# A change to a kernel

A Trainium2 kernel in raw Bass. Each change is traced through the code before it is run; then its result is given, and at the end why.

## The inputs

From the reference program:

~~~python
kernel_name = 'mk_dlrm_tower_d1_rec_r8_99ea77'
~~~

The reference program's inputs, by name, type and shape:

~~~text
r_dense_features: float32 [512, 128]
ids: int32 [512, 26]
tbl_0: float32 [1250, 128]
tbl_1: float32 [12500, 128]
tbl_2: float32 [1000, 128]
tbl_3: float32 [1000, 128]
tbl_4: float32 [1000, 128]
tbl_5: float32 [1250, 128]
tbl_6: float32 [12500, 128]
tbl_7: float32 [125000, 128]
tbl_8: float32 [12500, 128]
tbl_9: float32 [1000, 128]
tbl_10: float32 [1000, 128]
tbl_11: float32 [1250, 128]
tbl_12: float32 [12500, 128]
tbl_13: float32 [12500, 128]
tbl_14: float32 [1250, 128]
tbl_15: float32 [1250, 128]
tbl_16: float32 [1250, 128]
tbl_17: float32 [1000, 128]
tbl_18: float32 [1000, 128]
tbl_19: float32 [1250, 128]
tbl_20: float32 [1000, 128]
tbl_21: float32 [12500, 128]
tbl_22: float32 [1000, 128]
tbl_23: float32 [1250, 128]
tbl_24: float32 [1250, 128]
tbl_25: float32 [1250, 128]
W_top1: float32 [607, 512]
b_top1: float32 [512]
W_top2: float32 [512, 256]
b_top2: float32 [256]
W_top3: float32 [256, 1]
~~~

## The kernel

This version passes the check below.

~~~python
import concourse.bass as bass
from concourse import mybir
from contextlib import ExitStack
P = 128
B, D = 512, 128
TABLES = 26
F = TABLES + 1
TILES = B // P
S, Q = 4, 32
BLOCK = 32
PER_DMA = P // BLOCK
BLOCKS = B // BLOCK
R = P // BLOCK
E = Q // R
ONEHOT = [2, 3, 4, 9, 10, 17, 18]
NOH = len(ONEHOT)
MIXED = 20
OH_ROWS, OH_CHUNKS = 1000, 8
OH_K = OH_ROWS // OH_CHUNKS
GATHERED = [t for t in range(TABLES) if t not in ONEHOT]
NGA = len(GATHERED)
NWIDE = NGA % PER_DMA
GATHERED.remove(MIXED)
GATHERED.insert(NWIDE - 1, MIXED)
LOOKUPS = ONEHOT + [MIXED]
MIXED_TILE = TILES // 2
SLOTS = [t + 1 for t in ONEHOT] + [0] + [t + 1 for t in GATHERED]
DENSE_SLOT = NOH
DMAS = NGA // PER_DMA
TILE_DMAS = NWIDE + R * DMAS
WIDE_SLOT = DENSE_SLOT + 1
GATHER_SLOT = WIDE_SLOT + NWIDE
PARTS = [(0, DMAS - 1), (DMAS - 1, DMAS)]
ROW_BUFS, WIDE_BUFS = R, 2
FP = 32
STATIONARY = (S - 1) * FP + F
G1 = F - 1
PAIRS = F * (F - 1) // 2
PAIR_CHUNKS = 3
PC = PAIRS // PAIR_CHUNKS
H1, H2 = 512, 256
M1, M2 = H1 // P, H2 // P
BANK = 512
QB = BANK // (S * G1)
BANKS = E // QB
WARM_UP = 9
RAW_BUFS, PART_BUFS = 3, 3
OH_BUFS, OH_BUFS_A = 10, 2
ACT_CHUNK = OH_CHUNKS - 1
HALF = OH_CHUNKS // 2
PACK = 5
STARTS = range(1, F - 1, PACK)
def rectangle(a):
    return [(f, g) for g in range(a, min(a + PACK, F)) for f in range(a)]
def diagonal(n):
    return [(a + i, a + i + n) for a in STARTS for i in range(PACK - n)]
PACKED = {}
ORDER = []
for part, members in ([(("rectangle", a), rectangle(a)) for a in (*STARTS, F - 1)]
                      + [(("diagonal", n), diagonal(n)) for n in range(1, PACK)]):
    PACKED[part] = len(ORDER)
    ORDER += members
assert len(ORDER) == len(set(ORDER)) == PAIRS
LATE = 14
assert (NOH, NWIDE, R, TILES) == (7, 3, 4, 4)
def wide_tables(t):
    return NWIDE if t < MIXED_TILE else NWIDE - 1
def lookup_rows(i):
    return slice(0 if i < NOH else MIXED_TILE * P, B)
def tower(nc, ids_gather, ids_oh, dense, tables, gather_tables, w1_dense, w1_pairs, b1, w2, b2, w3, y):
    f32, f32r, i32 = mybir.dt.float32, mybir.dt.float32r, mybir.dt.int32
    ALU, ACT = mybir.AluOpType, mybir.ActivationFunctionType
    with ExitStack() as ctx:
        def sb(name, shape, dt=f32):
            return ctx.enter_context(nc.sbuf_tensor(name, shape, dt))
        def sem(name):
            return ctx.enter_context(nc.semaphore(name))
        ids_sb = sb("ids_sb", [P, TILES + 1, TILE_DMAS], i32)
        index = sb("index", [P, TILES * TILE_DMAS], i32)
        ids_rep = sb("ids_rep", [P, NOH + 1, B], i32)
        dense_sb = sb("dense_sb", [P, TILES, D])
        wide = sb("wide", [P, WIDE_BUFS, NWIDE, D])
        rows = sb("rows", [P, ROW_BUFS, DMAS, D])
        feat = sb("feat", [P, TILES, Q, S, FP])
        ident = sb("ident", [P, P])
        row_no_i = sb("row_no_i", [P, OH_CHUNKS], i32)
        row_no = sb("row_no", [P, OH_CHUNKS])
        minus_row_no = sb("minus_row_no", [P, 1])
        distance = sb("distance", [P, B])
        raw = sb("raw", [P, RAW_BUFS, OH_CHUNKS, D])
        hi = sb("hi", [P, PART_BUFS, OH_CHUNKS, D], f32r)
        lo = sb("lo", [P, PART_BUFS, OH_CHUNKS, D], f32r)
        onehot = sb("onehot", [P, OH_BUFS, B], f32r)
        onehot_a = sb("onehot_a", [P, OH_BUFS_A, B], f32r)
        gram = sb("gram", [P, 2, Q, G1])
        turned = sb("turned", [P, G1, Q])
        packed = sb("packed", [P, PAIRS])
        pairsT = sb("pairsT", [PC, PAIR_CHUNKS, P])
        w1_dense_sb = sb("w1_dense_sb", [P, 2, H1])
        w1_dense_sum = sb("w1_dense_sum", [P, H1])
        w1_pairs_sb = sb("w1_pairs_sb", [PC, PAIR_CHUNKS, H1])
        w2_sb = sb("w2_sb", [P, M1, H2])
        w3_sb = sb("w3_sb", [P, M2])
        b1_sb = sb("b1_sb", [P, M1])
        b2_sb = sb("b2_sb", [P, M2])
        h1 = sb("h1", [P, M1, P])
        h2 = sb("h2", [P, M2, P])
        y_sb = sb("y_sb", [1, B])
        ps = ctx.enter_context(nc.psum_tensor("ps", [P, 8, BANK], f32))
        ps_feat = [ps[:, 0], ps[:, 1]]
        ps_gram = [ps[:, 2:4], ps[:, 4:6]]
        ps_zt = ps[:, 6]
        ps_mlp = ps[:, 7]
        ps_lookup = [ps[:, 4 + i % 2] for i in range(NOH)] + [ps_mlp]
        h1_sums = [[(ps_mlp, ps_zt)[m // (M1 // 2)][:, m % (M1 // 2) * P:(m % (M1 // 2) + 1) * P] for m in range(M1)]
                   for t in range(TILES - 1)]
        h1_sums.append([bank[:, 0:P] for bank in (*ps_feat, ps_gram[1][:, 0], ps_gram[1][:, 1])])
        ps_h2b = [ps_zt if t != TILES - 2 else ps_gram[0][:, 1] for t in range(TILES)]
        ps_y = [ps_mlp if t != TILES - 2 else ps_gram[0][:, 0] for t in range(TILES)]
        ids_landed, ids_oh_landed = sem("ids_landed"), [sem(f"ids_oh_landed{i}") for i in range(NOH + 1)]
        dense_landed, w1_landed, w23_landed = sem("dense_landed"), sem("w1_landed"), sem("w23_landed")
        raw_landed = [[sem(f"raw_landed{i}_{half}") for half in range(2)] for i in range(RAW_BUFS)]
        rows_landed = [[sem(f"rows_landed{i}_{j}") for j in range(len(PARTS))] for i in range(ROW_BUFS)]
        wide_landed = [sem(f"wide_landed{i}") for i in range(WIDE_BUFS)]
        ident_ready, pad_ready = sem("ident_ready"), sem("pad_ready")
        row_no_i_ready, row_no_ready, minus_row_no_ready = (sem("row_no_i_ready"), sem("row_no_ready"),
                                                            sem("minus_row_no_ready"))
        gram_pad_ready = sem("gram_pad_ready")
        index_ready, dense_weights_ready = sem("index_ready"), sem("dense_weights_ready")
        hi_ready, lo_ready, onehot_used = sem("hi_ready"), sem("lo_ready"), sem("onehot_used")
        onehot_ready, distance_ready, onehot_a_ready = sem("onehot_ready"), sem("distance_ready"), sem("onehot_a_ready")
        lookup_out, dense_done, dense_out = sem("lookup_out"), sem("dense_done"), sem("dense_out")
        wide_done, wide_out, feat_done, feat_out = sem("wide_done"), sem("wide_out"), sem("feat_done"), sem("feat_out")
        gram_done, gram_out_v, gram_out_a = sem("gram_done"), sem("gram_out_v"), sem("gram_out_a")
        turned_ready, packed_v, packed_a = sem("turned_ready"), sem("packed_v"), sem("packed_a")
        zt_done, zt_out = sem("zt_done"), sem("zt_out")
        h1a_done, h1b_done, h1a_out, h1b_out = sem("h1a_done"), sem("h1b_done"), sem("h1a_out"), sem("h1b_out")
        h2a_done, h2b_done, h2a_out, h2b_out = sem("h2a_done"), sem("h2b_done"), sem("h2a_out"), sem("h2b_out")
        y_done, y_out, y_stored = sem("y_done"), sem("y_out"), sem("y_stored")
        def slot_of_all_rows(slot):
            return feat[:, :, :, :, slot].rearrange("d t (r e) s -> d (t r) s e", e=E)
        def pads(t0, t1):
            return feat[:, t0:t1, :, :, F:FP].rearrange("d t q s f -> d (t q s) f")
        def band(s):
            return F if s == S - 1 else Q
        def product_block(r, s, banks):
            products = ps_gram[r % 2][:, :, 0:QB * S * G1].rearrange("p k (i s g) -> p k i s g", s=S, g=G1)
            return products[s * Q:s * Q + band(s), banks, :, s, :]
        def gram_block(t, r, s, banks):
            return gram[s * Q:s * Q + band(s), t % 2, r * E:(r + 1) * E, :].rearrange(
                "p (k i) g -> p k i g", i=QB)[:, banks]
        def evacuations(t, r):
            if t * R + r == BLOCKS - 1:
                return [slice(k, k + 1) for k in range(BANKS)]
            return [slice(0, BANKS)]
        block = ctx.enter_context(nc.Block())
        @block.gpsimd
        def _(pool):
            pool.iota(row_no_i[:, :], pattern=[[1, OH_CHUNKS]], base=0,
                      channel_multiplier=OH_CHUNKS).then_inc(row_no_i_ready, 1)
            pool.memset(ident[:, :], 0.0).then_inc(ident_ready, 1)
            pool.wait_ge(ident_ready, 1)
            pool.affine_select(out=ident[:, :], in_=ident[:, :], compare_op=ALU.not_equal, fill=1.0, base=0,
                               pattern=[[-1, P]], channel_multiplier=1).then_inc(ident_ready, 1)
            pool.memset(pads(0, TILES // 2), 0.0).then_inc(pad_ready, 1)
            pool.wait_ge(index_ready, 1)
            def gather(out, t, n):
                return pool.indirect_dma_start(
                    out=out, out_offset=None, in_=gather_tables,
                    in_offset=bass.IndirectOffsetOnAxis(ap=index[:, t * TILE_DMAS + n:t * TILE_DMAS + n + 1], axis=0))
            def gather_tile(t):
                if t >= WIDE_BUFS:
                    pool.wait_ge(wide_done, t - WIDE_BUFS + 1)
                for m in range(wide_tables(t)):
                    gather(wide[:, t % WIDE_BUFS, m, :], t, m).then_inc(wide_landed[t % WIDE_BUFS], 16)
                for slot in range(R):
                    if t:
                        pool.wait_ge(feat_done, (t - 1) * R * len(PARTS) + (slot + 1) * len(PARTS))
                    for j, (a, b) in enumerate(PARTS):
                        for m in range(a, b):
                            gather(rows[:, slot, m, :], t, NWIDE + slot * DMAS + m).then_inc(rows_landed[slot][j], 16)
            for t in range(TILES):
                gather_tile(t)
        @block.sync
        def _(sp):
            sp.dma_start(ids_sb[:, :, :], ids_gather).then_inc(ids_landed, 16)
            def load_ids(i):
                sp.dma_start(ids_rep[:, i, :], ids_oh[i, :].partition_broadcast(P)).then_inc(ids_oh_landed[i], 16)
            def load_table(i):
                src = tables[LOOKUPS[i]].rearrange("(p c) d -> p c d", c=OH_CHUNKS)
                for half in range(2):
                    c = half * HALF
                    for a, b in ((0, 112), (112, OH_K)):
                        sp.dma_start(raw[a:b, i % RAW_BUFS, c:c + HALF],
                                     src[a:b, c:c + HALF]).then_inc(raw_landed[i % RAW_BUFS][half], 16)
            load_ids(0)
            load_table(0)
            load_ids(1)
            load_table(1)
            load_ids(2)
            sp.dma_start(dense_sb[:, :, :], dense.rearrange("(t p) d -> p t d", p=P)).then_inc(dense_landed, 16)
            load_table(2)
            for i in range(RAW_BUFS, NOH + 1):
                load_ids(i)
                sp.wait_ge(lo_ready, 2 * (i - RAW_BUFS + 1))
                load_table(i)
            sp.dma_start(w1_dense_sb[:, :, :], w1_dense.rearrange("(k p) n -> p k n", p=P)).then_inc(w1_landed, 16)
            sp.dma_start(w1_pairs_sb[:, :, :], w1_pairs.rearrange("(k p) n -> p k n", p=PC)).then_inc(w1_landed, 16)
            sp.dma_start(b1_sb[:, :], b1).then_inc(w1_landed, 16)
            sp.dma_start(w2_sb[:, :, :], w2.rearrange("(k p) n -> p k n", p=P)).then_inc(w23_landed, 16)
            sp.dma_start(w3_sb[:, :], w3).then_inc(w23_landed, 16)
            sp.dma_start(b2_sb[:, :], b2).then_inc(w23_landed, 16)
            sp.wait_ge(y_out, TILES)
            sp.dma_start(y.rearrange("b o -> o b"), y_sb[:, :]).then_inc(y_stored, 16)
            sp.wait_ge(y_stored, 16)
        @block.scalar
        def _(act):
            def high_part(i):
                if i >= PART_BUFS:
                    act.wait_ge(onehot_used, OH_CHUNKS * (i - PART_BUFS + 1))
                for half in range(2):
                    c = half * HALF
                    act.wait_ge(raw_landed[i % RAW_BUFS][half], 32 * (i // RAW_BUFS + 1))
                    nc.scalar.activation(hi[0:OH_K, i % PART_BUFS, c:c + HALF], raw[0:OH_K, i % RAW_BUFS, c:c + HALF],
                                         ACT.Copy).then_inc(hi_ready, 1)
            def lookup_evacuate(i):
                act.wait_ge(onehot_used, OH_CHUNKS * (i + 1))
                slot, first = (i, 0) if i < NOH else (WIDE_SLOT + NWIDE - 1, MIXED_TILE * R)
                for a, b in ((0, R), (R, BLOCKS)) if i == NOH - 1 else ((first, BLOCKS),):
                    nc.scalar.activation(
                        slot_of_all_rows(slot)[:, a:b],
                        ps_lookup[i][:, (a - first) * BLOCK:(b - first) * BLOCK]
                        .rearrange("d (k s e) -> d k s e", s=S, e=E), ACT.Copy).then_inc(lookup_out, 1)
            def dense_evacuate():
                act.wait_ge(dense_done, 1)
                nc.scalar.activation(
                    slot_of_all_rows(DENSE_SLOT),
                    ps_zt[:, :].rearrange("d (k s e) -> d k s e", s=S, e=E), ACT.Copy).then_inc(dense_out, 1)
            def one_hot(i):
                if i == 0:
                    act.wait_ge(minus_row_no_ready, 1)
                act.wait_ge(ids_oh_landed[i], 16)
                if i >= OH_BUFS_A:
                    act.wait_ge(onehot_used, OH_CHUNKS * (i - OH_BUFS_A + 1))
                if i:
                    act.wait_ge(onehot_a_ready, i)
                batch = lookup_rows(i)
                nc.scalar.activation(distance[0:OH_K, batch], ids_rep[0:OH_K, i, batch], ACT.Abs,
                                     bias=minus_row_no[0:OH_K, :]).then_inc(distance_ready, 1)
                act.wait_ge(distance_ready, i + 1)
                nc.scalar.activation(onehot_a[0:OH_K, i % OH_BUFS_A, batch], distance[0:OH_K, batch], ACT.Relu, bias=1.0,
                                     scale=-1.0).then_inc(onehot_a_ready, 1)
            def wide_evacuate(t):
                act.wait_ge(wide_done, t + 1)
                for m in range(wide_tables(t)):
                    last = nc.scalar.activation(
                        slot_of_all_rows(WIDE_SLOT + m)[:, t * R:(t + 1) * R],
                        ps_feat[0][:, m * P:(m + 1) * P].rearrange("d (r s e) -> d r s e", s=S, e=E), ACT.Copy)
                last.then_inc(wide_out, 1)
            def feat_evacuate(k):
                t, r = divmod(k, R)
                for j, (a, b) in enumerate(PARTS):
                    act.wait_ge(feat_done, k * len(PARTS) + j + 1)
                    first = GATHER_SLOT + a * PER_DMA
                    nc.scalar.activation(
                        feat[:, t, r * E:(r + 1) * E, :, first:first + (b - a) * PER_DMA].rearrange("d e s f -> d f s e"),
                        ps_feat[j][:, 0:(b - a) * P].rearrange("d (f s e) -> d f s e", s=S, e=E),
                        ACT.Copy).then_inc(feat_out, 1)
            def gram_evacuate(t, r):
                if t >= 2:
                    act.wait_ge(turned_ready, 2 * (t - 1))
                for banks in evacuations(t, r):
                    act.wait_ge(gram_done, (t * R + r) * BANKS + banks.stop)
                    for s in range(S // 2):
                        last = nc.scalar.activation(gram_block(t, r, s, banks), product_block(r, s, banks), ACT.Copy)
                last.then_inc(gram_out_a, 1)
            def pack_rectangles(starts):
                for a in starts:
                    n = min(PACK, F - a)
                    at = PACKED["rectangle", a]
                    step = nc.scalar.activation(packed[:, at:at + n * a].rearrange("p (g f) -> p g f", f=a),
                                                turned[:, a - 1:a - 1 + n, 0:a], ACT.Copy)
                return step
            def pack_tile(t):
                act.wait_ge(turned_ready, 2 * t + 1)
                if t:
                    act.wait_ge(zt_done, t)
                pack_rectangles([a for a in (*STARTS, F - 1) if a >= LATE])
                act.wait_ge(turned_ready, 2 * t + 2)
                pack_rectangles([a for a in STARTS if a < LATE]).then_inc(packed_a, 1)
            def h1_first_half(t):
                act.wait_ge(h1a_done, t + 1)
                if t == 0:
                    act.wait_ge(w1_landed, 48)
                for m in range(M1 // 2):
                    last = nc.scalar.activation(h1[:, m, :], h1_sums[t][m], ACT.Relu,
                                                bias=b1_sb[:, m:m + 1])
                last.then_inc(h1a_out, 1)
            def h2_first_half(t):
                act.wait_ge(h2a_done, t + 1)
                if t == 0:
                    act.wait_ge(w23_landed, 48)
                nc.scalar.activation(h2[:, 0, :], ps_mlp[:, 0:P], ACT.Relu, bias=b2_sb[:, 0:1]).then_inc(h2a_out, 1)
            high_part(0)
            one_hot(0)
            high_part(1)
            for i in range(NOH):
                one_hot(i + 1)
                if i + 2 <= NOH:
                    high_part(i + 2)
                lookup_evacuate(i)
                if i == 0:
                    dense_evacuate()
                elif i == 2:
                    wide_evacuate(0)
                elif i > 2:
                    feat_evacuate(i - 3)
            gram_evacuate(0, 0)
            wide_evacuate(1)
            gram_evacuate(0, 1)
            feat_evacuate(R)
            lookup_evacuate(NOH)
            gram_evacuate(0, 2)
            feat_evacuate(R + 1)
            gram_evacuate(0, 3)
            pack_tile(0)
            gram_evacuate(1, 0)
            gram_evacuate(1, 1)
            feat_evacuate(R + 2)
            h1_first_half(0)
            feat_evacuate(R + 3)
            h2_first_half(0)
            wide_evacuate(2)
            gram_evacuate(1, 2)
            feat_evacuate(2 * R)
            gram_evacuate(1, 3)
            feat_evacuate(2 * R + 1)
            pack_tile(1)
            gram_evacuate(2, 0)
            gram_evacuate(2, 1)
            feat_evacuate(2 * R + 2)
            h1_first_half(1)
            feat_evacuate(2 * R + 3)
            h2_first_half(1)
            wide_evacuate(3)
            gram_evacuate(2, 2)
            feat_evacuate(3 * R)
            gram_evacuate(2, 3)
            pack_tile(2)
            feat_evacuate(3 * R + 1)
            gram_evacuate(3, 0)
            gram_evacuate(3, 1)
            h1_first_half(2)
            feat_evacuate(3 * R + 2)
            feat_evacuate(3 * R + 3)
            gram_evacuate(3, 2)
            gram_evacuate(3, 3)
            pack_tile(3)
            h2_first_half(2)
            h1_first_half(3)
            h2_first_half(3)
        @block.vector
        def _(dve):
            def low_part(i, half):
                dve.wait_ge(hi_ready, 2 * i + half + 1)
                if i >= PART_BUFS:
                    dve.wait_ge(onehot_used, OH_CHUNKS * (i - PART_BUFS + 1))
                c = half * HALF
                nc.vector.tensor_tensor(lo[0:OH_K, i % PART_BUFS, c:c + HALF], raw[0:OH_K, i % RAW_BUFS, c:c + HALF],
                                        hi[0:OH_K, i % PART_BUFS, c:c + HALF].bitcast(f32),
                                        ALU.subtract).then_inc(lo_ready, 1)
            def one_hots(i, c0, c1):
                if c0 == 0:
                    dve.wait_ge(ids_oh_landed[i], 16)
                for c in range(c0, c1):
                    n = i * ACT_CHUNK + c
                    if n >= OH_BUFS:
                        old_i, old_c = divmod(n - OH_BUFS, ACT_CHUNK)
                        dve.wait_ge(onehot_used, old_i * OH_CHUNKS + old_c + 1)
                    batch = lookup_rows(i)
                    nc.vector.tensor_scalar(onehot[0:OH_K, n % OH_BUFS, batch], ids_rep[0:OH_K, i, batch],
                                            row_no[0:OH_K, c:c + 1], None, ALU.is_equal).then_inc(onehot_ready, 1)
            def gram_evacuate(t, r):
                for banks in evacuations(t, r):
                    dve.wait_ge(gram_done, (t * R + r) * BANKS + banks.stop)
                    for s in range(S // 2, S):
                        last = nc.vector.tensor_copy(gram_block(t, r, s, banks), product_block(r, s, banks))
                last.then_inc(gram_out_v, 1)
            def turn(t):
                dve.wait_ge(gram_out_v, (t + 1) * R)
                dve.wait_ge(gram_out_a, (t + 1) * R)
                if t:
                    dve.wait_ge(packed_a, t)
                    dve.wait_ge(packed_v, t)
                for a, b in ((LATE, F), (1, LATE)):
                    nc.vector.transpose(turned[:, a - 1:b - 1, :], gram[:, t % 2, :, a - 1:b - 1]
                                        .rearrange("p q g -> p g q")).then_inc(turned_ready, 1)
            def pack_diagonals(t):
                dve.wait_ge(turned_ready, 2 * t + 2)
                if t:
                    dve.wait_ge(zt_done, t)
                for n in range(1, PACK):
                    at, k = PACKED["diagonal", n], PACK - n
                    last = nc.vector.tensor_copy(
                        packed[:, at:at + k * len(STARTS)].rearrange("p (k i) -> p k i", i=k),
                        bass.AP(tensor=turned, offset=n * Q + 1,
                                ap=[[G1 * Q, P], [PACK * (Q + 1), len(STARTS)], [Q + 1, k]]))
                last.then_inc(packed_v, 1)
            def zt_evacuate(t):
                dve.wait_ge(zt_done, t + 1)
                for a, b in ((0, 1), (1, PAIR_CHUNKS)):
                    nc.vector.tensor_copy(pairsT[:, a:b, :], ps_zt[0:PC, a * P:b * P]
                                          .rearrange("p (c b) -> p c b", b=P)).then_inc(zt_out, 1)
            def h1_second_half(t):
                for m in range(M1 // 2, M1):
                    dve.wait_ge(h1b_done, t + 1 + (m - M1 // 2 if t == TILES - 1 else 0))
                    nc.vector.tensor_scalar(h1[:, m, :], h1_sums[t][m], b1_sb[:, m:m + 1], 0.0,
                                            ALU.add, ALU.max).then_inc(h1b_out, 1)
            def h2_second_half(t):
                dve.wait_ge(h2b_done, t + 1)
                if t == 0:
                    dve.wait_ge(w23_landed, 48)
                nc.vector.tensor_scalar(h2[:, 1, :], ps_h2b[t][:, 0:P], b2_sb[:, 1:2], 0.0,
                                        ALU.add, ALU.max).then_inc(h2b_out, 1)
            def y_evacuate(t):
                dve.wait_ge(y_done, t + 1)
                nc.vector.tensor_copy(y_sb[0:1, t * P:(t + 1) * P].rearrange("o (r s e) -> o s r e", r=R, s=S),
                                      ps_y[t][0:1, 0:P].rearrange("o (s r e) -> o s r e", s=S, r=R)).then_inc(y_out, 1)
            dve.wait_ge(row_no_i_ready, 1)
            nc.vector.tensor_copy(row_no[:, :], row_no_i[:, :]).then_inc(row_no_ready, 1)
            dve.wait_ge(row_no_ready, 1)
            nc.vector.tensor_scalar(minus_row_no[:, :], row_no[:, ACT_CHUNK:ACT_CHUNK + 1], -1.0, None,
                                    ALU.mult).then_inc(minus_row_no_ready, 1)
            nc.vector.memset(pads(TILES // 2, TILES), 0.0).then_inc(pad_ready, 1)
            dve.wait_ge(ids_landed, 16)
            nc.vector.tensor_tensor(index[:, :].rearrange("p (t m) -> p t m", m=TILE_DMAS), ids_sb[:, 0:TILES, :],
                                    ids_sb[:, TILES:TILES + 1, :].to_broadcast([P, TILES, TILE_DMAS]),
                                    ALU.add).then_inc(index_ready, 1)
            one_hots(0, 0, 3)
            low_part(0, 0)
            one_hots(0, 3, HALF)
            low_part(0, 1)
            one_hots(0, HALF, ACT_CHUNK)
            for i in range(1, NOH):
                one_hots(i, 0, 1)
                low_part(i, 0)
                one_hots(i, 1, HALF)
                low_part(i, 1)
                one_hots(i, HALF, ACT_CHUNK)
            nc.vector.memset(gram[(S - 1) * Q:P], 0.0).then_inc(gram_pad_ready, 1)
            one_hots(NOH, 0, 1)
            low_part(NOH, 0)
            one_hots(NOH, 1, HALF)
            low_part(NOH, 1)
            dve.wait_ge(gram_pad_ready, 1)
            gram_evacuate(0, 0)
            one_hots(NOH, HALF, ACT_CHUNK)
            dve.wait_ge(w1_landed, 48)
            nc.vector.tensor_tensor(w1_dense_sum[:, :], w1_dense_sb[:, 0, :], w1_dense_sb[:, 1, :],
                                    ALU.add).then_inc(dense_weights_ready, 1)
            for r in range(1, R):
                gram_evacuate(0, r)
            for t in range(1, TILES - 1):
                turn(t - 1)
                pack_diagonals(t - 1)
                gram_evacuate(t, 0)
                gram_evacuate(t, 1)
                zt_evacuate(t - 1)
                h1_second_half(t - 1)
                h2_second_half(t - 1)
                gram_evacuate(t, 2)
                if t == 1:
                    y_evacuate(0)
                gram_evacuate(t, 3)
            turn(2)
            pack_diagonals(2)
            y_evacuate(1)
            gram_evacuate(3, 0)
            zt_evacuate(2)
            gram_evacuate(3, 1)
            h1_second_half(2)
            gram_evacuate(3, 2)
            gram_evacuate(3, 3)
            turn(3)
            pack_diagonals(3)
            h2_second_half(2)
            zt_evacuate(3)
            y_evacuate(2)
            h1_second_half(3)
            h2_second_half(3)
            y_evacuate(3)
        @block.tensor
        def _(pe):
            def lookup(i, chunks=range(OH_CHUNKS)):
                if 2 <= i < NOH:
                    pe.wait_ge(lookup_out, i - 1)
                batch = lookup_rows(i)
                out = ps_lookup[i][:, 0:batch.stop - batch.start]
                for c in chunks:
                    if c % HALF == 0:
                        pe.wait_ge(hi_ready, 2 * i + c // HALF + 1)
                    if c == ACT_CHUNK:
                        pe.wait_ge(onehot_a_ready, i + 1)
                        matrix = onehot_a[0:OH_K, i % OH_BUFS_A, batch]
                    else:
                        pe.wait_ge(onehot_ready, i * ACT_CHUNK + c + 1)
                        matrix = onehot[0:OH_K, (i * ACT_CHUNK + c) % OH_BUFS, batch]
                    nc.tensor.matmul(out, hi[0:OH_K, i % PART_BUFS, c], matrix,
                                     start=(c == 0), stop=False)
                    if c % HALF == 0:
                        pe.wait_ge(lo_ready, 2 * i + c // HALF + 1)
                    last = nc.tensor.matmul(out, lo[0:OH_K, i % PART_BUFS, c], matrix,
                                            start=False, stop=(c == OH_CHUNKS - 1))
                    last.then_inc(onehot_used, 1)
            def dense_transpose():
                pe.wait_ge(dense_landed, 16)
                for t in range(TILES):
                    last = nc.tensor.transpose(ps_zt[:, t * P:(t + 1) * P], dense_sb[:, t, :], ident[:, :])
                last.then_inc(dense_done, 1)
            def wide_transpose(t):
                if t:
                    pe.wait_ge(feat_out, (t * R - 1) * len(PARTS) + 1)
                landed = sum(wide_tables(u) for u in range(t % WIDE_BUFS, t + 1, WIDE_BUFS))
                pe.wait_ge(wide_landed[t % WIDE_BUFS], 16 * landed)
                for m in range(wide_tables(t)):
                    last = nc.tensor.transpose(ps_feat[0][:, m * P:(m + 1) * P], wide[:, t % WIDE_BUFS, m, :],
                                               ident[:, :])
                last.then_inc(wide_done, 1)
            def feat_transpose(k):
                slot, use = k % ROW_BUFS, k // ROW_BUFS
                for j, (a, b) in enumerate(PARTS):
                    if j == 0 and slot == 0:
                        pe.wait_ge(wide_out, use + 1)
                    elif k:
                        pe.wait_ge(feat_out, (k - 1) * len(PARTS) + j + 1)
                    pe.wait_ge(rows_landed[slot][j], 16 * (b - a) * (use + 1))
                    for m in range(a, b):
                        last = nc.tensor.transpose(ps_feat[j][:, (m - a) * P:(m - a + 1) * P], rows[:, slot, m, :],
                                                   ident[:, :])
                    last.then_inc(feat_done, 1)
            def gram_products(t, r, banks=range(BANKS)):
                pe.wait_ge(feat_out, (t * R + r + 1) * len(PARTS))
                if t * R + r >= 2:
                    pe.wait_ge(gram_out_v, t * R + r - 1)
                    pe.wait_ge(gram_out_a, t * R + r - 1)
                for e in range(E):
                    q = r * E + e
                    bank, i = divmod(e, QB)
                    if bank not in banks:
                        continue
                    last = nc.tensor.matmul(ps_gram[r % 2][0:STATIONARY, bank, i * S * G1:(i + 1) * S * G1],
                                            feat[:, t, q].rearrange("d s f -> d (s f)")[:, 0:STATIONARY], feat[:, t, q, :, 1:F],
                                            start=True, stop=True)
                    if i == QB - 1:
                        last.then_inc(gram_done, 1)
            def zt_transpose(t):
                pe.wait_ge(packed_v, t + 1)
                pe.wait_ge(packed_a, t + 1)
                if t == TILES - 1:
                    pe.wait_ge(h1b_out, t * M1 // 2)
                elif t:
                    pe.wait_ge(h2b_out, t)
                for c in range(PAIR_CHUNKS):
                    last = nc.tensor.transpose(ps_zt[0:PC, c * P:(c + 1) * P], packed[:, c * PC:(c + 1) * PC],
                                               ident[:, :])
                last.then_inc(zt_done, 1)
            def layer1_dense(t, m):
                dense_t = feat[:, t, :, :, DENSE_SLOT].rearrange("d q s -> d s q")
                nc.tensor.matmul(h1_sums[t][m], w1_dense_sum[:, m * P:(m + 1) * P], dense_t, start=True, stop=False)
            def layer1_pairs(t, m):
                for c in range(PAIR_CHUNKS):
                    if m == 0 and c < 2:
                        pe.wait_ge(zt_out, 2 * t + c + 1)
                    last = nc.tensor.matmul(h1_sums[t][m], w1_pairs_sb[:, c, m * P:(m + 1) * P], pairsT[:, c, :],
                                            start=False, stop=(c == PAIR_CHUNKS - 1))
                return last
            def layer1_first_half(t):
                if t == 0:
                    pe.wait_ge(lookup_out, NOH + 2)
                    pe.wait_ge(dense_weights_ready, 1)
                    pe.wait_ge(w1_landed, 48)
                else:
                    pe.wait_ge(y_out, t)
                for m in range(M1 // 2):
                    layer1_dense(t, m)
                    last = layer1_pairs(t, m)
                last.then_inc(h1a_done, 1)
            def layer1_second_half(t):
                for m in range(M1 // 2, M1):
                    layer1_dense(t, m)
                    last = layer1_pairs(t, m)
                last.then_inc(h1b_done, 1)
            def last_layer1_dense(units):
                pe.wait_ge(feat_out, BLOCKS * len(PARTS))
                pe.wait_ge(gram_out_v, BLOCKS)
                pe.wait_ge(gram_out_a, BLOCKS)
                for m in units:
                    layer1_dense(TILES - 1, m)
            def last_layer1_pairs():
                for m in range(M1):
                    last = layer1_pairs(TILES - 1, m)
                    if m >= M1 // 2:
                        last.then_inc(h1b_done, 1)
                    elif m == M1 // 2 - 1:
                        last.then_inc(h1a_done, 1)
            def layer2(t):
                if t == 0:
                    pe.wait_ge(w23_landed, 48)
                pe.wait_ge(h1a_out, t + 1)
                if t == TILES - 1:
                    pe.wait_ge(h2a_out, t)
                if t == TILES - 2:
                    pe.wait_ge(gram_out_v, BLOCKS - 1)
                    pe.wait_ge(gram_out_a, BLOCKS - 1)
                for m in range(M2):
                    for c in range(M1):
                        if m == 0 and c >= M1 // 2:
                            pe.wait_ge(h1b_out, t * M1 // 2 + c - M1 // 2 + 1)
                        last = nc.tensor.matmul((ps_mlp, ps_h2b[t])[m][:, 0:P], w2_sb[:, c, m * P:(m + 1) * P],
                                                h1[:, c, :], start=(c == 0), stop=(c == M1 - 1))
                    last.then_inc((h2a_done, h2b_done)[m], 1)
            def layer3(t):
                for c in range(M2):
                    pe.wait_ge((h2a_out, h2b_out)[c], t + 1)
                    last = nc.tensor.matmul(ps_y[t][0:1, 0:P], w3_sb[:, c:c + 1], h2[:, c, :],
                                            start=(c == 0), stop=(c == M2 - 1))
                last.then_inc(y_done, 1)
            def warm_up():
                for k in range(WARM_UP):
                    nc.tensor.matmul(ps_zt[:, 0:P], ident[:, :], ident[:, :], start=True, stop=True)
            pe.wait_ge(ident_ready, 2)
            warm_up()
            for i in range(NOH):
                lookup(i)
                if i == 0:
                    dense_transpose()
                elif i == 2:
                    wide_transpose(0)
                elif i > 2:
                    feat_transpose(i - 3)
            pe.wait_ge(pad_ready, 2)
            pe.wait_ge(dense_out, 1)
            pe.wait_ge(lookup_out, NOH)
            gram_products(0, 0)
            lookup(NOH, range(HALF))
            wide_transpose(1)
            pe.wait_ge(lookup_out, NOH + 1)
            gram_products(0, 1)
            feat_transpose(R)
            lookup(NOH, range(HALF, OH_CHUNKS))
            gram_products(0, 2)
            feat_transpose(R + 1)
            gram_products(0, 3)
            gram_products(1, 0)
            gram_products(1, 1)
            zt_transpose(0)
            feat_transpose(R + 2)
            layer1_first_half(0)
            layer1_second_half(0)
            feat_transpose(R + 3)
            layer2(0)
            wide_transpose(2)
            gram_products(1, 2)
            feat_transpose(2 * R)
            layer3(0)
            gram_products(1, 3)
            feat_transpose(2 * R + 1)
            gram_products(2, 0)
            gram_products(2, 1)
            zt_transpose(1)
            feat_transpose(2 * R + 2)
            layer1_first_half(1)
            layer1_second_half(1)
            feat_transpose(2 * R + 3)
            layer2(1)
            wide_transpose(3)
            gram_products(2, 2)
            feat_transpose(3 * R)
            gram_products(2, 3)
            layer3(1)
            gram_products(3, 0)
            feat_transpose(3 * R + 1)
            zt_transpose(2)
            gram_products(3, 1)
            layer1_first_half(2)
            feat_transpose(3 * R + 2)
            layer1_second_half(2)
            gram_products(3, 2, banks=[0])
            feat_transpose(3 * R + 3)
            gram_products(3, 2, banks=[1])
            gram_products(3, 3)
            layer2(2)
            last_layer1_dense(range(M1 - 1))
            zt_transpose(3)
            layer3(2)
            last_layer1_dense([M1 - 1])
            last_layer1_pairs()
            layer2(3)
            layer3(3)
def kernel(**inputs):
    import numpy as _np
    import concourse.bacc as _bacc
    from concourse import mybir as _mybir
    from concourse.bass_utils import run_bass_kernel_spmd as _run
    nc = _bacc.Bacc("TRN2", target_bir_lowering=False, num_devices=1)
    ids = _np.asarray(inputs["ids"])
    w1 = _np.asarray(inputs["W_top1"])
    reference_pair = {}
    for f in range(F):
        for g in range(f + 1, F):
            reference_pair[f, g] = len(reference_pair)
    order = [D + reference_pair[min(SLOTS[f], SLOTS[g]), max(SLOTS[f], SLOTS[g])] for f, g in ORDER]
    by_tile = ids[:, GATHERED].reshape(TILES, P, NGA)
    wide = by_tile[:, :, :NWIDE].transpose(1, 0, 2)
    blocks = (by_tile[:, :, NWIDE:].reshape(TILES, R, BLOCK, DMAS, PER_DMA).transpose(4, 2, 0, 1, 3)
              .reshape(P, TILES, R * DMAS))
    starts = _np.cumsum([0] + [inputs[f"tbl_{i}"].shape[0] for i in GATHERED[:-1]]).astype(_np.int32)
    starts_wide = _np.tile(starts[:NWIDE], (P, 1))
    starts_blocks = _np.tile(_np.repeat(starts[NWIDE:].reshape(DMAS, PER_DMA).T, BLOCK, axis=0), (1, R))
    laid = {
        "ids_gather": _np.concatenate([
            _np.concatenate([wide, blocks], axis=2),
            _np.concatenate([starts_wide, starts_blocks], axis=1)[:, None, :]], axis=1),
        "gather_tables": _np.concatenate([_np.asarray(inputs[f"tbl_{i}"]) for i in GATHERED], axis=0),
        "ids_oh": ids[:, LOOKUPS].T,
        "dense": inputs["r_dense_features"],
        **{f"tbl_{i}": inputs[f"tbl_{i}"] for i in LOOKUPS},
        "w1_dense": _np.concatenate([w1[0:D], w1[D + PAIRS:]], axis=0),
        "w1_pairs": w1[order],
        "b1": _np.asarray(inputs["b_top1"]).reshape(M1, P).T,
        "w2": inputs["W_top2"],
        "b2": _np.asarray(inputs["b_top2"]).reshape(M2, P).T,
        "w3": _np.asarray(inputs["W_top3"]).reshape(M2, P).T,
    }
    arrays, args = {}, {}
    for name, a in laid.items():
        a = _np.ascontiguousarray(a)
        arrays[f"in_{name}"] = a
        args[name] = nc.dram_tensor(f"in_{name}", a.shape, _mybir.dt.from_np(a.dtype), kind="ExternalInput").ap()
    args["tables"] = {i: args.pop(f"tbl_{i}") for i in LOOKUPS}
    out = nc.dram_tensor("y", (B, 1), _mybir.dt.float32, kind="ExternalOutput").ap()
    tower(nc, y=out, **args)
    r = _run(nc, [arrays], core_ids=[0])
    return r.results[0]["y"]
~~~

## The check

Each version is built for the chip and then run in the instruction-level simulator with its race detector on. The run must end, and the outputs must be finite and agree with the reference within bounds. A version can fail by a data race, a semaphore race, a deadlock, NaN or inf, wrong values, a read of memory that it has not written, or a refusal by the build. The simulator fills memory that was never written with NaN and refuses most reads of bytes that still belong to an earlier tile.

## Change 1, to the kernel above

~~~diff
--- before.py
+++ after.py
@@ -33,7 +33,6 @@
 PARTS = [(0, DMAS - 1), (DMAS - 1, DMAS)]
 ROW_BUFS, WIDE_BUFS = R, 2
 FP = 32
-STATIONARY = (S - 1) * FP + F
 G1 = F - 1
 PAIRS = F * (F - 1) // 2
 PAIR_CHUNKS = 3
@@ -41,8 +40,7 @@
 H1, H2 = 512, 256
 M1, M2 = H1 // P, H2 // P
 BANK = 512
-QB = BANK // (S * G1)
-BANKS = E // QB
+QB = BANK // FP
 WARM_UP = 9
 RAW_BUFS, PART_BUFS = 3, 3
 OH_BUFS, OH_BUFS_A = 10, 2
@@ -92,7 +90,6 @@
         lo = sb("lo", [P, PART_BUFS, OH_CHUNKS, D], f32r)
         onehot = sb("onehot", [P, OH_BUFS, B], f32r)
         onehot_a = sb("onehot_a", [P, OH_BUFS_A, B], f32r)
-        gram = sb("gram", [P, 2, Q, G1])
         turned = sb("turned", [P, G1, Q])
         packed = sb("packed", [P, PAIRS])
         pairsT = sb("pairsT", [PC, PAIR_CHUNKS, P])
@@ -109,14 +106,16 @@
         ps = ctx.enter_context(nc.psum_tensor("ps", [P, 8, BANK], f32))
         ps_feat = [ps[:, 0], ps[:, 1]]
         ps_gram = [ps[:, 2:4], ps[:, 4:6]]
+        ps_gram_rows = [banks.rearrange("p k (i f) -> p (k i) f", f=FP) for banks in ps_gram]
         ps_zt = ps[:, 6]
         ps_mlp = ps[:, 7]
         ps_lookup = [ps[:, 4 + i % 2] for i in range(NOH)] + [ps_mlp]
         h1_sums = [[(ps_mlp, ps_zt)[m // (M1 // 2)][:, m % (M1 // 2) * P:(m % (M1 // 2) + 1) * P] for m in range(M1)]
                    for t in range(TILES - 1)]
-        h1_sums.append([bank[:, 0:P] for bank in (*ps_feat, ps_gram[1][:, 0], ps_gram[1][:, 1])])
-        ps_h2b = [ps_zt if t != TILES - 2 else ps_gram[0][:, 1] for t in range(TILES)]
-        ps_y = [ps_mlp if t != TILES - 2 else ps_gram[0][:, 0] for t in range(TILES)]
+        h1_sums.append([bank[:, 0:P] for bank in (*ps_feat, ps_gram[0][:, 1], ps_mlp)])
+        ps_h2a = [ps_mlp if t != TILES - 1 else ps_gram[1][:, 0] for t in range(TILES)]
+        ps_h2b = [ps_zt if t != TILES - 2 else ps_gram[0][:, 0] for t in range(TILES)]
+        ps_y = [ps_mlp, ps_mlp, ps_gram[0][:, 0], ps_gram[1][:, 1]]
         ids_landed, ids_oh_landed = sem("ids_landed"), [sem(f"ids_oh_landed{i}") for i in range(NOH + 1)]
         dense_landed, w1_landed, w23_landed = sem("dense_landed"), sem("w1_landed"), sem("w23_landed")
         raw_landed = [[sem(f"raw_landed{i}_{half}") for half in range(2)] for i in range(RAW_BUFS)]
@@ -125,13 +124,12 @@
         ident_ready, pad_ready = sem("ident_ready"), sem("pad_ready")
         row_no_i_ready, row_no_ready, minus_row_no_ready = (sem("row_no_i_ready"), sem("row_no_ready"),
                                                             sem("minus_row_no_ready"))
-        gram_pad_ready = sem("gram_pad_ready")
         index_ready, dense_weights_ready = sem("index_ready"), sem("dense_weights_ready")
         hi_ready, lo_ready, onehot_used = sem("hi_ready"), sem("lo_ready"), sem("onehot_used")
         onehot_ready, distance_ready, onehot_a_ready = sem("onehot_ready"), sem("distance_ready"), sem("onehot_a_ready")
         lookup_out, dense_done, dense_out = sem("lookup_out"), sem("dense_done"), sem("dense_out")
         wide_done, wide_out, feat_done, feat_out = sem("wide_done"), sem("wide_out"), sem("feat_done"), sem("feat_out")
-        gram_done, gram_out_v, gram_out_a = sem("gram_done"), sem("gram_out_v"), sem("gram_out_a")
+        gram_done = sem("gram_done")
         turned_ready, packed_v, packed_a = sem("turned_ready"), sem("packed_v"), sem("packed_a")
         zt_done, zt_out = sem("zt_done"), sem("zt_out")
         h1a_done, h1b_done, h1a_out, h1b_out = sem("h1a_done"), sem("h1b_done"), sem("h1a_out"), sem("h1b_out")
@@ -141,18 +139,6 @@
             return feat[:, :, :, :, slot].rearrange("d t (r e) s -> d (t r) s e", e=E)
         def pads(t0, t1):
             return feat[:, t0:t1, :, :, F:FP].rearrange("d t q s f -> d (t q s) f")
-        def band(s):
-            return F if s == S - 1 else Q
-        def product_block(r, s, banks):
-            products = ps_gram[r % 2][:, :, 0:QB * S * G1].rearrange("p k (i s g) -> p k i s g", s=S, g=G1)
-            return products[s * Q:s * Q + band(s), banks, :, s, :]
-        def gram_block(t, r, s, banks):
-            return gram[s * Q:s * Q + band(s), t % 2, r * E:(r + 1) * E, :].rearrange(
-                "p (k i) g -> p k i g", i=QB)[:, banks]
-        def evacuations(t, r):
-            if t * R + r == BLOCKS - 1:
-                return [slice(k, k + 1) for k in range(BANKS)]
-            return [slice(0, BANKS)]
         block = ctx.enter_context(nc.Block())
         @block.gpsimd
         def _(pool):
@@ -266,14 +252,6 @@
                         feat[:, t, r * E:(r + 1) * E, :, first:first + (b - a) * PER_DMA].rearrange("d e s f -> d f s e"),
                         ps_feat[j][:, 0:(b - a) * P].rearrange("d (f s e) -> d f s e", s=S, e=E),
                         ACT.Copy).then_inc(feat_out, 1)
-            def gram_evacuate(t, r):
-                if t >= 2:
-                    act.wait_ge(turned_ready, 2 * (t - 1))
-                for banks in evacuations(t, r):
-                    act.wait_ge(gram_done, (t * R + r) * BANKS + banks.stop)
-                    for s in range(S // 2):
-                        last = nc.scalar.activation(gram_block(t, r, s, banks), product_block(r, s, banks), ACT.Copy)
-                last.then_inc(gram_out_a, 1)
             def pack_rectangles(starts):
                 for a in starts:
                     n = min(PACK, F - a)
@@ -300,7 +278,7 @@
                 act.wait_ge(h2a_done, t + 1)
                 if t == 0:
                     act.wait_ge(w23_landed, 48)
-                nc.scalar.activation(h2[:, 0, :], ps_mlp[:, 0:P], ACT.Relu, bias=b2_sb[:, 0:1]).then_inc(h2a_out, 1)
+                nc.scalar.activation(h2[:, 0, :], ps_h2a[t][:, 0:P], ACT.Relu, bias=b2_sb[:, 0:1]).then_inc(h2a_out, 1)
             high_part(0)
             one_hot(0)
             high_part(1)
@@ -315,46 +293,30 @@
                     wide_evacuate(0)
                 elif i > 2:
                     feat_evacuate(i - 3)
-            gram_evacuate(0, 0)
             wide_evacuate(1)
-            gram_evacuate(0, 1)
             feat_evacuate(R)
             lookup_evacuate(NOH)
-            gram_evacuate(0, 2)
             feat_evacuate(R + 1)
-            gram_evacuate(0, 3)
             pack_tile(0)
-            gram_evacuate(1, 0)
-            gram_evacuate(1, 1)
             feat_evacuate(R + 2)
             h1_first_half(0)
             feat_evacuate(R + 3)
             h2_first_half(0)
             wide_evacuate(2)
-            gram_evacuate(1, 2)
             feat_evacuate(2 * R)
-            gram_evacuate(1, 3)
             feat_evacuate(2 * R + 1)
             pack_tile(1)
-            gram_evacuate(2, 0)
-            gram_evacuate(2, 1)
             feat_evacuate(2 * R + 2)
             h1_first_half(1)
             feat_evacuate(2 * R + 3)
             h2_first_half(1)
             wide_evacuate(3)
-            gram_evacuate(2, 2)
             feat_evacuate(3 * R)
-            gram_evacuate(2, 3)
             pack_tile(2)
             feat_evacuate(3 * R + 1)
-            gram_evacuate(3, 0)
-            gram_evacuate(3, 1)
             h1_first_half(2)
             feat_evacuate(3 * R + 2)
             feat_evacuate(3 * R + 3)
-            gram_evacuate(3, 2)
-            gram_evacuate(3, 3)
             pack_tile(3)
             h2_first_half(2)
             h1_first_half(3)
@@ -380,20 +342,13 @@
                     batch = lookup_rows(i)
                     nc.vector.tensor_scalar(onehot[0:OH_K, n % OH_BUFS, batch], ids_rep[0:OH_K, i, batch],
                                             row_no[0:OH_K, c:c + 1], None, ALU.is_equal).then_inc(onehot_ready, 1)
-            def gram_evacuate(t, r):
-                for banks in evacuations(t, r):
-                    dve.wait_ge(gram_done, (t * R + r) * BANKS + banks.stop)
-                    for s in range(S // 2, S):
-                        last = nc.vector.tensor_copy(gram_block(t, r, s, banks), product_block(r, s, banks))
-                last.then_inc(gram_out_v, 1)
             def turn(t):
-                dve.wait_ge(gram_out_v, (t + 1) * R)
-                dve.wait_ge(gram_out_a, (t + 1) * R)
+                dve.wait_ge(gram_done, (t + 1) * R)
                 if t:
                     dve.wait_ge(packed_a, t)
                     dve.wait_ge(packed_v, t)
                 for a, b in ((LATE, F), (1, LATE)):
-                    nc.vector.transpose(turned[:, a - 1:b - 1, :], gram[:, t % 2, :, a - 1:b - 1]
+                    nc.vector.transpose(turned[:, a - 1:b - 1, :], ps_gram_rows[t % 2][:, :, a - 1:b - 1]
                                         .rearrange("p q g -> p g q")).then_inc(turned_ready, 1)
             def pack_diagonals(t):
                 dve.wait_ge(turned_ready, 2 * t + 2)
@@ -447,40 +402,27 @@
                 one_hots(i, 1, HALF)
                 low_part(i, 1)
                 one_hots(i, HALF, ACT_CHUNK)
-            nc.vector.memset(gram[(S - 1) * Q:P], 0.0).then_inc(gram_pad_ready, 1)
             one_hots(NOH, 0, 1)
             low_part(NOH, 0)
             one_hots(NOH, 1, HALF)
             low_part(NOH, 1)
-            dve.wait_ge(gram_pad_ready, 1)
-            gram_evacuate(0, 0)
             one_hots(NOH, HALF, ACT_CHUNK)
             dve.wait_ge(w1_landed, 48)
             nc.vector.tensor_tensor(w1_dense_sum[:, :], w1_dense_sb[:, 0, :], w1_dense_sb[:, 1, :],
                                     ALU.add).then_inc(dense_weights_ready, 1)
-            for r in range(1, R):
-                gram_evacuate(0, r)
             for t in range(1, TILES - 1):
                 turn(t - 1)
                 pack_diagonals(t - 1)
-                gram_evacuate(t, 0)
-                gram_evacuate(t, 1)
                 zt_evacuate(t - 1)
                 h1_second_half(t - 1)
                 h2_second_half(t - 1)
-                gram_evacuate(t, 2)
                 if t == 1:
                     y_evacuate(0)
-                gram_evacuate(t, 3)
             turn(2)
             pack_diagonals(2)
             y_evacuate(1)
-            gram_evacuate(3, 0)
             zt_evacuate(2)
-            gram_evacuate(3, 1)
             h1_second_half(2)
-            gram_evacuate(3, 2)
-            gram_evacuate(3, 3)
             turn(3)
             pack_diagonals(3)
             h2_second_half(2)
@@ -538,21 +480,15 @@
                         last = nc.tensor.transpose(ps_feat[j][:, (m - a) * P:(m - a + 1) * P], rows[:, slot, m, :],
                                                    ident[:, :])
                     last.then_inc(feat_done, 1)
-            def gram_products(t, r, banks=range(BANKS)):
+            def gram_products(t, r):
                 pe.wait_ge(feat_out, (t * R + r + 1) * len(PARTS))
-                if t * R + r >= 2:
-                    pe.wait_ge(gram_out_v, t * R + r - 1)
-                    pe.wait_ge(gram_out_a, t * R + r - 1)
-                for e in range(E):
-                    q = r * E + e
-                    bank, i = divmod(e, QB)
-                    if bank not in banks:
-                        continue
-                    last = nc.tensor.matmul(ps_gram[r % 2][0:STATIONARY, bank, i * S * G1:(i + 1) * S * G1],
-                                            feat[:, t, q].rearrange("d s f -> d (s f)")[:, 0:STATIONARY], feat[:, t, q, :, 1:F],
-                                            start=True, stop=True)
-                    if i == QB - 1:
-                        last.then_inc(gram_done, 1)
+                if t >= 2:
+                    pe.wait_ge(turned_ready, 2 * (t - 1))
+                for q in range(r * E, (r + 1) * E):
+                    for s in range(S):
+                        last = nc.tensor.matmul(ps_gram_rows[t % 2][s * Q:(s + 1) * Q, q, 0:G1], feat[:, t, q, s, :],
+                                                feat[:, t, q, s, 1:F], start=True, stop=True)
+                last.then_inc(gram_done, 1)
             def zt_transpose(t):
                 pe.wait_ge(packed_v, t + 1)
                 pe.wait_ge(packed_a, t + 1)
@@ -592,8 +528,7 @@
                 last.then_inc(h1b_done, 1)
             def last_layer1_dense(units):
                 pe.wait_ge(feat_out, BLOCKS * len(PARTS))
-                pe.wait_ge(gram_out_v, BLOCKS)
-                pe.wait_ge(gram_out_a, BLOCKS)
+                pe.wait_ge(turned_ready, 2 * (TILES - 1))
                 for m in units:
                     layer1_dense(TILES - 1, m)
             def last_layer1_pairs():
@@ -610,13 +545,12 @@
                 if t == TILES - 1:
                     pe.wait_ge(h2a_out, t)
                 if t == TILES - 2:
-                    pe.wait_ge(gram_out_v, BLOCKS - 1)
-                    pe.wait_ge(gram_out_a, BLOCKS - 1)
+                    pe.wait_ge(turned_ready, 2 * (TILES - 1))
                 for m in range(M2):
                     for c in range(M1):
                         if m == 0 and c >= M1 // 2:
                             pe.wait_ge(h1b_out, t * M1 // 2 + c - M1 // 2 + 1)
-                        last = nc.tensor.matmul((ps_mlp, ps_h2b[t])[m][:, 0:P], w2_sb[:, c, m * P:(m + 1) * P],
+                        last = nc.tensor.matmul((ps_h2a[t], ps_h2b[t])[m][:, 0:P], w2_sb[:, c, m * P:(m + 1) * P],
                                                 h1[:, c, :], start=(c == 0), stop=(c == M1 - 1))
                     last.then_inc((h2a_done, h2b_done)[m], 1)
             def layer3(t):
@@ -685,9 +619,8 @@
             layer1_first_half(2)
             feat_transpose(3 * R + 2)
             layer1_second_half(2)
-            gram_products(3, 2, banks=[0])
             feat_transpose(3 * R + 3)
-            gram_products(3, 2, banks=[1])
+            gram_products(3, 2)
             gram_products(3, 3)
             layer2(2)
             last_layer1_dense(range(M1 - 1))
~~~

### Trace

1. The hunks in order.
   - `STATIONARY` and `BANKS` go, and `QB = BANK // FP` = 16 is left unused.
   - The SBUF buffer `gram` goes. `ps_gram_rows` views banks 2-3 and banks 4-5 as [P, 32, 32].
   - `h1_sums[3]` becomes banks 0, 1, 3, 7. `ps_h2a` is new: bank 7, and bank 4 for t=3. `ps_h2b[2]` moves from bank 3 to bank 2. `ps_y` becomes banks 7, 7, 2, 5.
   - `gram_pad_ready`, `gram_out_v`, `gram_out_a`, their helpers and both `gram_evacuate` functions go.
   - `turn` reads PSUM after `gram_done`.
   - `gram_products` writes four 32-row products per q, waits on `turned_ready` and increments `gram_done` once per call.
   - `last_layer1_dense` and `layer2` wait on `turned_ready`. `gram_products(3, 2)` is no longer split.

2. Are names left behind? `STATIONARY`, `BANKS`, `gram`, `band`, `evacuations` and the three semaphores lose every use with their definitions. Both engines' `gram_evacuate` calls are removed from the loops and the tails. No printed line refers to a missing name.

3. Is the new matmul legal and right? Stationary `feat[:, t, q, s, :]` is [128, 32] and moving `feat[:, t, q, s, 1:F]` is [128, 26]. The output is partitions 32s to 32s+31, columns 32·(q%16) to +25 of bank q//16. For q=0, s=3 that is partitions 96-127, columns 0-25 of the first bank. For q=31, columns 480-505 of the second bank. No output crosses a bank. The Trainium skill's tensor-engine page gives the output start at 0/32/64/96 as the column tile, and K is full, so there is a single row tile. Every product is `start=True, stop=True`, so a cleared bit elsewhere in the bank harms no sum. The moving operand has no uninitialised columns. The stationary pads 27-31 are zeroed, and PE waits `pad_ready` for 2. That closes the NaN question.

4. Does `turn` read written bytes in the right layout? It reads g = 0..12 or 13..25 for all q and all 128 partitions, all of which four `gram_products` calls write. The 32×32 blocks turn (32s+f, q) into (32s+q, f), the layout `turned` had. The source is fp32 in PSUM, which VectorE may read at an aligned address, and the output is SBUF. `LATE`=14 splits at g index 13, giving 13 blocks of 32 on each side.

5. `gram_done` counts: PE increments it after (0,0)…(3,3) in program order. `turn(0)` waits 4, `turn(1)` 8, `turn(3)` 16. These match one increment per call.

6. Reuse of the gram banks. Tile 0 uses banks 2-3, unused before. Tile 1 uses banks 4-5, last used by the lookups: `lookup_out` reaches 8 once both halves of i=6 are out, and PE waits `NOH + 1` = 8 before `gram_products(0, 1)`. Tile 2 waits `turned_ready` 2 (`turn(0)` complete), and tile 3 waits 4. While DVE turns one pair of banks, PE writes only the other pair. This holds.

7. Is there a cycle? First trip: `turn(0)` needs feat_out 8, evacuated in ACT's lookup loop. `gram_products(1, 1)` needs feat_out 12, given by `feat_evacuate(R + 1)` ahead of `pack_tile(0)`. Middle: `gram_products(2, 1)` needs 20, and `feat_evacuate(2 * R + 1)` precedes `pack_tile(1)`. `turn(1)` needs gram_done 8, and gram (1,3) precedes on PE with only feat_out 16 and `layer3(0)` ahead, whose h2 evacuations DVE and ACT do earlier. Last: `turn(2)` needs 12, and gram (2,3) waits feat_out 24. `pack_tile(2)` precedes `feat_evacuate(13)`, but `zt_transpose(2)` follows feat_transpose(13), which needs only feat_out 26 from block 12. gram (3,3) needs 32, and ACT reaches block 15 after `h1_first_half(2)`, which PE feeds first. No cycle appears.

8. Tail banks, t=2. `layer2(2)` writes h2a into bank 7 after `h1a_out` 3, and h2b into `ps_gram[0][:, 0]`, bank 2, after `turned_ready` 6, so `turn(2)` is finished. `last_layer1_dense(range(3))` writes banks 0, 1 and 3 after feat_out 32 and turned_ready 6. Those are free, and DVE meanwhile reads banks 4-5 in `turn(3)`.

9. What does `layer3(2)` overwrite? `ps_y[2]` is `ps_gram[0][:, 0]`, also bank 2, columns 0:128, partition 0. `ps_h2b[2]` is the same bank, columns 0:128, all partitions. Before the change they were banks 0 and 1 of that pair. In `layer3` the wait for c=0 is `h2a_out` ≥ 3 only. The wait `h2b_out` ≥ 3 comes at c=1, after the first matmul has been issued with `start=True`. So the c=0 matmul writes bank 2 while `h2_second_half(2)`, a VectorE read of `ps_h2b[2][:, 0:P]`, may be unfinished.

10. Does an earlier PE wait cover that read? Between `layer2(2)` and `layer3(2)`, PE waits feat_out 32, turned_ready 6, packed_v 4, packed_a 4 and `h1b_out` 6. DVE's order is `h1_second_half(2)`, `turn(3)`, `pack_diagonals(3)`, `h2_second_half(2)`, so `packed_v` 4 and `h1b_out` 6 both fire before the h2b read. The `h2a_out` 3 increment comes from ACT, whose `h2_first_half(2)` waits only h2a_done. `pack_tile(3)` waits turned_ready 8, also before the read. No semaphore reaches PE from the h2b read before the c=0 matmul.

11. Other iterations: for t=0 and 1, y is in bank 7, where h2a was just evacuated under `h2a_out`, and h2b is in bank 6. For t=3, h2a is bank 4, h2b bank 6, y bank 5. `layer2(3)` follows packed_v 4, so `turn(3)` has left banks 4-5. `h1_sums[3][3]` in bank 7 is written after `layer3(2)`'s h2a_out 3. Only t=2 is exposed.

12. Weighing. The layout, counts and gram reuse hold. The fault is the shared bank 2 of `ps_h2b[2]` and `ps_y[2]`: a TensorE write and a VectorE read of the same bytes with nothing between them. In time the read probably goes first, since three transposes and ACT work lie between, so values would likely survive, but an ordering-based race detector should report it on any schedule. The forecast is a data race.

Verdict before the run: it fails with a data race (chance of passing: 5 in 100).

### Result

The version failed with a data race.

~~~text
PsumBankConflict: PSUM bank conflict (core 0): PE WRITE(ps) and the earlier DVE READ(ps) both use PSUM bank 2, partitions 0-31, and nothing orders them: the earlier instruction is DVE instruction #118 and engine PE is only synchronized with DVE instructions through #117.
Prior Instruction I-828 : DVE TensorScalarPtr wait:S[h2b_done]>=3 out=[dt.float32@h2_set+128:[[256, 128], [1, 128]]] in=[dt.float32@ps_set+1024:[[4096, 128], [1, 128]], dt.float32@b2_sb_set+1:[[2, 128], [1, 1]], 0] op0=AluOpType.add reverse0=False op1=AluOpType.max reverse1=False apply_transpose=False is_tensor_scalar_addr=False is_scalar_tensor_tensor=False is_tensor_tensor_scan=False negate_second_output=False  update:S[h2b_out]++1
Current Instruction I-1903 :  PE Matmult wait:S[h2a_out]>=3 out=[dt.float32@ps_set+1024:[[4096, 1], [1, 128]]] in=[dt.float32@h2_set:[[256, 128], [1, 128]], dt.float32@w3_sb_set:[[2, 128], [1, 1]]] start_tensor_calc=True stop_tensor_calc=False tile_size=(128, 32) tile_position=(0, 0) 
~~~

## Trying a fix

Steps 9 and 10 found it: I-1903, `layer3(2)`'s c=0 matmul, writes bank 2 under `h2a_out` 3 while I-828, DVE #118, reads `ps_h2b[2]`; PE knows DVE only through #117. `ps_y[2]` must leave bank 2; bank 5 is free once `packed_v` reaches 4.

~~~diff
--- before.py
+++ after.py
@@ -116,5 +116,5 @@
         ps_h2a = [ps_mlp if t != TILES - 1 else ps_gram[1][:, 0] for t in range(TILES)]
         ps_h2b = [ps_zt if t != TILES - 2 else ps_gram[0][:, 0] for t in range(TILES)]
-        ps_y = [ps_mlp, ps_mlp, ps_gram[0][:, 0], ps_gram[1][:, 1]]
+        ps_y = [ps_mlp, ps_mlp, ps_gram[1][:, 1], ps_gram[1][:, 1]]
         ids_landed, ids_oh_landed = sem("ids_landed"), [sem(f"ids_oh_landed{i}") for i in range(NOH + 1)]
         dense_landed, w1_landed, w23_landed = sem("dense_landed"), sem("w1_landed"), sem("w23_landed")
~~~

`zt_transpose(3)` waits `packed_v` 4, after `turn(3)` has read bank 5, so `layer3(2)` may write there. The new risk is `layer3(3)` overwriting the same bank: `layer2(3)` first waits `h1b_out` 8, which DVE raises after `y_evacuate(2)`. Open sums lie in banks 0, 1, 3 and 7, so `start=True` in bank 5 clears none. No wait is added, hence no new cycle; a pass is expected unless a later fault was hidden. Chance of passing: 94 in 100.

The patched version passed the check.

The run confirms that no reported conflict is left under the simulator's check; it was not run on a chip. The patch cures the fault by moving `ps_y[2]` to bank 5. It adds no wait and gives up only separate banks for the last two y sums. "`ps_y[2]` must leave bank 2" is too strong: a wait for `h2b_out` 3 before the c=0 matmul of `layer3(2)` would also order the write after the read; that was not run. "Open sums lie in banks 0, 1, 3 and 7" is false for `layer3(2)`: bank 7's opens afterwards, with `last_layer1_dense([M1 - 1])`.

## Why change 1 failed

Two engines' accesses to one PSUM bank and quadrant need an order that a semaphore gives. In the kernel before the change, waiting on `h2a_out` alone was enough at c=0, because `ps_h2b[2]` lay in bank 3 and `ps_y[2]` in bank 2.

The Trainium skill's PSUM page supplies the rule: a TensorE write and a VectorE read there at once raise `PSUM_COLLISION`. A chip is therefore exposed, with an error or overwritten h2 inputs. Whether the two overlap in time is not run.

The trace in hindsight. The forecast of a data race was right, and steps 9 and 10 decided it. Recounted and agreeing: `lookup_out` 8 before tile 1, `gram_done` 4 to 16, `feat_out` 12, 20, 26 and 32, `h1b_out` 6. Step 12's "values would likely survive" is a timing guess, not run. The result fits its view that the detector judges by order, since it reports the read as the earlier instruction. The gram layout and gram reuse stand unchanged in the patched version, which supports steps 3 to 7 under this check. Step 11's bank 5 for t=3 also stands there, now shared with t=2. Step 7's "only feat_out 16 and `layer3(0)` ahead" is false: `wide_transpose(2)` and `feat_transpose(2 * R)` also lie ahead of gram (1,3), and the latter waits `wide_out` 3. ACT raises that in `wide_evacuate(2)`, ahead of `pack_tile(1)`, so no cycle follows.

To carry over. When a change relocates PSUM outputs, list for each iteration which outputs now share a bank and quadrant. For the first matmul into each, whatever its `start` flag, check that its own wait or an earlier one, not a later chunk's, covers the other engines' earlier reads and writes there.
